# Shrinking the segment ring from five to four, with separate buffers for the first block's rows and a later weight load

A Trainium2 kernel in raw Bass, reviewed for correctness before it was run.

## The reference

~~~python
import numpy as np
import jax
import jax.numpy as jnp
def _softmax(x, axis=-1):
    return jax.nn.softmax(x, axis=axis)
def _gelu(x):
    return jax.nn.gelu(x, approximate=True)
def _silu(x):
    return jax.nn.silu(x)
def _sigmoid(x):
    return jax.nn.sigmoid(x)
def _layernorm(x, axis=-1, eps=1e-05):
    m = jnp.mean(x, axis=axis, keepdims=True)
    v = jnp.var(x, axis=axis, keepdims=True)
    return (x - m) / jnp.sqrt(v + eps)
def _scatter_add(tgt, idx, src, axis=0):
    return tgt.at[idx].add(src)
def _segment_sum(src, seg, n):
    return jax.ops.segment_sum(src, seg, n)
kernel_name = 'mk_gnn_resnorm_d1_gnn_r8_1375a5'
def setup_inputs(seed: int=0):
    np.random.seed(seed)
    _w = jnp.asarray
    def _rec_inputs():
        import jax
        import jax.numpy as jnp
        _gk = jax.random.key(seed)
        x = -0.000202 + 1 * jax.random.normal(jax.random.fold_in(_gk, 1), (6250, 128), jnp.float32)
        _s = jax.random.randint(jax.random.fold_in(_gk, 2), (50000,), 0, 6250, jnp.int32)
        _d = jax.random.randint(jax.random.fold_in(_gk, 3), (50000,), 0, 6250, jnp.int32)
        _loop = jnp.arange(6250, dtype=jnp.int32)
        src = jnp.concatenate([_s, _d, _loop])
        dst = jnp.concatenate([_d, _s, _loop])
        _o = jnp.argsort(dst, stable=True)
        src = src[_o]
        dst = dst[_o]
        edge_type_40 = jax.random.randint(jax.random.fold_in(_gk, 13), (106250,), 0, 40, jnp.int32)
        return (x, src, dst, edge_type_40)
    x, src, dst, edge_type_40 = _rec_inputs()
    def _L0_gnn_setup():
        import jax, jax.numpy as jnp
        import numpy as np
        N, E, D, R = (6250, 200000, 128, 40)
        DIFFUSION_STEPS = 1
        key = jax.random.key(seed)
        ks = jax.random.split(key, 8)
        return {'h': jax.random.normal(ks[0], (N, D), dtype=jnp.float32), 'rFeatures': jax.random.normal(ks[1], (R, D), dtype=jnp.float32), 'relation_weights': jax.random.normal(ks[2], (R, D, D), dtype=jnp.float32) * (1.0 / np.sqrt(D)), 'loop_weight': jax.random.normal(ks[3], (D, D), dtype=jnp.float32) * (1.0 / np.sqrt(D)), 'norm': jax.random.uniform(ks[4], (N, 1), dtype=jnp.float32), 'edge_src': jax.random.randint(ks[5], (E,), 0, N, dtype=jnp.int32), 'edge_dst': jax.random.randint(ks[6], (E,), 0, N, dtype=jnp.int32), 'edge_type': jax.random.randint(ks[7], (E,), 0, R, dtype=jnp.int32)}
    _L0_gnn_all = _L0_gnn_setup()
    _L0_gnn_in = {k: v for k, v in _L0_gnn_all.items() if k in ('rFeatures', 'relation_weights', 'loop_weight')}
    del _L0_gnn_all
    return {'x': x, 'src': src, 'dst': dst, 'edge_type_40': edge_type_40, 'L0_gnn_rFeatures': _L0_gnn_in['rFeatures'], 'L0_gnn_relation_weights': _L0_gnn_in['relation_weights'], 'L0_gnn_loop_weight': _L0_gnn_in['loop_weight']}
def reference(x, src, dst, edge_type_40, L0_gnn_rFeatures, L0_gnn_relation_weights, L0_gnn_loop_weight):
    import jax
    import jax.numpy as jnp
    def _L0_gnn_ref(h, rFeatures, relation_weights, loop_weight, norm, edge_src, edge_dst, edge_type):
        import jax, jax.numpy as jnp
        import numpy as np
        N, E, D, R = (6250, 200000, 128, 40)
        DIFFUSION_STEPS = 1
        n, d = h.shape
        r = relation_weights.shape[0]
        seg = edge_dst.astype(jnp.int32) * r + edge_type.astype(jnp.int32)
        for _ in range(DIFFUSION_STEPS):
            S = jax.ops.segment_sum(h[edge_src], seg, num_segments=n * r).reshape(n, r, d)
            cnt = jax.ops.segment_sum(jnp.ones(edge_src.shape, h.dtype), seg, num_segments=n * r).reshape(n, r)
            agg = jnp.einsum('nrd,rdf->nf', S, relation_weights) + cnt @ rFeatures
            h = agg * norm
        h = jax.nn.relu(h + h @ loop_weight)
        return h
    deg = jnp.maximum(jax.ops.segment_sum(jnp.ones(dst.shape, jnp.float32), dst, num_segments=6250), 1.0)
    deg_isqrt = deg ** (-0.5)
    x = _layernorm(x + _L0_gnn_ref(x, L0_gnn_rFeatures, L0_gnn_relation_weights, L0_gnn_loop_weight, deg_isqrt[:, None], src, dst, edge_type_40), axis=-1)
    return x
_drawn_inputs = setup_inputs
def setup_inputs(seed=0):
    import zlib
    import numpy as np
    out = dict(_drawn_inputs(seed))
    spreads = {}
    factors = {}
    for name, (base, spread) in spreads.items():
        noise = np.random.default_rng([zlib.crc32(name.encode()), seed]).standard_normal(out[name].shape)
        drawn = base * np.exp(spread * noise) if base else spread * noise
        out[name] = jnp.asarray(drawn.astype(out[name].dtype))
    for name, factor in factors.items():
        out[name] = (out[name] * factor).astype(out[name].dtype)
    return out
~~~

## The kernel before

This version passed the check below.

~~~python
from contextlib import ExitStack
import concourse.bass as bass
from concourse import mybir
ALU = mybir.AluOpType
AX = mybir.AxisListType
F32 = mybir.dt.float32
BF16 = mybir.dt.bfloat16
FP16 = mybir.dt.float16
I32 = mybir.dt.int32
F32R = mybir.dt.float32r
P = 128
N, E, D, R = 6250, 106250, 128, 40
EPS = 1e-05
BANK = 512
BLOCK = P
BLOCKS = -(-N // BLOCK)
LAST_ROWS = N - (BLOCKS - 1) * BLOCK
TPB = 17
TILES = BLOCKS * TPB
FULL = E // P
REST = E - FULL * P
assert TILES * P >= E
WIN = 12
COLS = R + 1
SEGS = 5
SEG = BLOCK + WIN
AHEAD = 5
COLS_T = TILES + TPB
POS = 20
POS_LOAD = 4
ROUND_SHIFT = 10
ROUND_MULT = -(-(1 << ROUND_SHIFT) // SEGS)
assert all(b * ROUND_MULT >> ROUND_SHIFT == b // SEGS for b in range(BLOCKS + 1))
HOTS = 9
HALF = 8
HALVES = [range(0, HALF), range(HALF, TPB)]
BANKS = 6
REUSE = 5
assert AHEAD >= REUSE
PAIR = 2
assert HALF % PAIR == 0
SAFE = 10
SUMS_FROM = 12
SUMS_LATE = 10
LN_STEPS = 10
W_LOAD = 5
W_LOADS = R // W_LOAD + 1
EARLY = 2
CHECKS = 7
CLEARS = range(0, 1), range(1, 2)
G_NODES = 448
G_CHUNKS = BLOCKS * BLOCK // G_NODES
G_RELS = 4
G_GROUPS = R // G_RELS
G_SETUP = 2
G_STEPS = 3 + R + 3 * G_CHUNKS
assert G_CHUNKS * G_NODES == BLOCKS * BLOCK and G_GROUPS * G_RELS == R
ROWS = 50
XP = N // ROWS
CHUNK = 10
CHUNKS = ROWS // CHUNK
PARTS = 2
def bank_of(k):
    return k % BANKS
assert all(bank_of(k) != bank_of(n % TPB) for k in range(TPB) for n in range(k + 1, k + REUSE))
def hot_of(k):
    return HOTS - 1 if k == TPB - 1 else k % (HOTS - 1)
def build(nc, x, src_main, src_rest, dst_main, dst_rest, type_main, type_rest, r_features, relation_w, loop_w, out):
    with ExitStack() as ctx:
        def sb(name, shape, dt):
            return ctx.enter_context(nc.sbuf_tensor(name, shape, dt))
        def psum(name, shape, dt=F32):
            return ctx.enter_context(nc.psum_tensor(name, shape, dt))
        def sem(name):
            return ctx.enter_context(nc.semaphore(name))
        x_parts = nc.dram_tensor("x_parts", [N, PARTS * D], F32, kind="Internal").ap()
        w = sb("w", [P, COLS, D], F32)
        loop = sb("loop", [P, D], F32)
        ident = sb("ident", [P, P], F32)
        ones = sb("ones", [P, P], F32)
        src = sb("src", [P, COLS_T], I32)
        dst_f = sb("dst_f", [P, COLS_T], F32)
        typ_f = sb("typ_f", [P, COLS_T], F32)
        rel_f = sb("rel_f", [P, COLS_T], F32)
        key_f = sb("key_f", [P, COLS_T], F32)
        pos = sb("pos", [1, BLOCKS * POS], I32)
        iota = sb("iota", [P, R * WIN], FP16)
        ring = sb("ring", [P, COLS, SEGS * SEG], F32)
        flat = ring[:].rearrange("p r n -> p (r n)")
        def pieces():
            at = 0
            while True:
                cols = yield (flat[:, at - cols:at] if at else None)
                at += cols
        def in_ring():
            made = pieces()
            next(made)
            return made.send
        piece = in_ring()
        x_all = piece(ROWS * D)[0:XP]
        parts_all = piece(ROWS * PARTS * D)[0:XP].bitcast(F32R).rearrange("p (n c d) -> p n c d", c=PARTS, d=D)
        dst, typ = (piece(COLS_T).bitcast(I32) for _ in range(2))
        head, head_next, head_seg, head_off, head_gap, blk_i, rounds, pos_2d = (
            piece(POS)[0:BLOCKS].bitcast(I32) for _ in range(8))
        after = piece(TILES)
        whole = piece(TPB * D).rearrange("p (k d) -> p k d", d=D)
        iota_i = piece(R * WIN).bitcast(I32)
        zeros = sb("zeros", [P, COLS, WIN], F32)
        worst = sb("worst", [P, CHECKS], F32)
        broken = sb("broken", [P, CHECKS], F32)
        broken_sum = sb("broken_sum", [1, 1], F32)
        general = sb("general", [1, 4], I32)
        piece = in_ring()
        g_agg, g_cnt = piece(BLOCKS * BLOCK), piece(BLOCKS * BLOCK)
        g_rows, g_rows_t, g_msg, g_type = (piece(P) for _ in range(4))
        g_hot, g_mask, g_from = piece(G_NODES), piece(R), piece(G_CHUNKS)
        idx = [sb(f"idx{h}", [P, len(HALVES[h])], I32) for h in range(2)]
        rows = sb("rows", [P, TPB, PARTS, D], F32R)
        hot = sb("hot", [P, HOTS, R * WIN], F32R)
        hot_node = sb("hot_node", [P, TPB, WIN], BF16)
        hot_type = sb("hot_type", [P, TPB, P], BF16)
        agg_sb = sb("agg_sb", [P, BLOCK], F32)
        cnt_sb = sb("cnt_sb", [P, BLOCK], F32)
        deg = sb("deg", [P, 1], F32)
        deg_root = sb("deg_root", [P, 1], F32)
        var_eps = sb("var_eps", [P, 1], F32)
        var_root = sb("var_root", [P, 1], F32)
        norm = sb("norm", [P, 1], F32)
        h_sb = sb("h_sb", [P, D], F32)
        x_blk = sb("x_blk", [P, D], F32)
        y_sb = sb("y_sb", [P, D], F32)
        y_sum = sb("y_sum", [P, 1], F32)
        mean = sb("mean", [P, 1], F32)
        y_mid = sb("y_mid", [P, D], F32)
        y_sq = sb("y_sq", [P, D], F32)
        rstd = sb("rstd", [P, 1], F32)
        out_sb = sb("out_sb", [P, D], F32)
        banks = [psum(f"win_ps{b}", [P, BANK]) for b in range(BANKS)]
        win_ps = [b[:, 0:COLS * WIN].rearrange("p (r n) -> p r n", n=WIN) for b in banks]
        agg_ps = psum("agg_ps", [P, BLOCK])
        fin_ps = psum("fin_ps", [P, D + 1])
        g_prod_ps = banks[5]
        g_turn_ps, g_agg_ps, g_cnt_ps = (
            banks[b][:, 0:n] for b, n in ((2, P), (3, G_NODES), (4, G_NODES)))
        broken_ps = fin_ps[0:1, 0:CHECKS]
        lo_ps = banks[0:2]
        x_loaded = [sem(f"x_loaded{c}") for c in range(CHUNKS)]
        edges_loaded = sem("edges_loaded")
        heads_loaded = sem("heads_loaded")
        w_loaded = sem("w_loaded")
        loop_loaded = sem("loop_loaded")
        loop_done = sem("loop_done")
        padded = sem("padded")
        iota_done = sem("iota_done")
        const_done = sem("const_done")
        split_act = sem("split_act")
        split_dve = sem("split_dve")
        first_high = sem("first_high")
        first_split = sem("first_split")
        parts_stored = sem("parts_stored")
        meta = sem("meta")
        lo_spread = sem("lo_spread")
        pos_done = sem("pos_done")
        pos_ready = sem("pos_ready")
        ring_zero = sem("ring_zero")
        broken_done = sem("broken_done")
        broken_summed = sem("broken_summed")
        path_known = sem("path_known")
        g_idx = sem("g_idx")
        g_gathered = sem("g_gathered")
        g_turned = sem("g_turned")
        g_copied = sem("g_copied")
        g_products = sem("g_products")
        g_step = sem("g_step")
        g_parts = sem("g_parts")
        idx_loaded = [sem(f"idx_loaded{h}") for h in range(2)]
        gathered = [sem(f"gathered{k}") for k in range(TPB)]
        types_ready = sem("types_ready")
        hot_ready = sem("hot_ready")
        tile_done = sem("tile_done")
        copied = sem("copied")
        added = sem("added")
        merged = sem("merged")
        cleared = sem("cleared")
        sums_done = sem("sums_done")
        agg_ready = sem("agg_ready")
        fin_done = sem("fin_done")
        ln = sem("ln")
        rooted = sem("rooted")
        x_blk_loaded = sem("x_blk_loaded")
        stored = sem("stored")
        def at_least(eng, s, v):
            if not isinstance(v, int) or v > 0:
                eng.wait_ge(s, v)
        def known(i, low):
            return not isinstance(i, int) or i >= low
        def seg_start(eng, block):
            if isinstance(block, int):
                return block % SEGS * SEG
            return eng.snap((block % SEGS) * SEG, min_val=0, max_val=(SEGS - 1) * SEG)
        def clear_ring(copy, segs):
            for s in segs:
                copy(ring[:, :, s * SEG:s * SEG + WIN], zeros[:])
                ins = copy(ring[:, :, s * SEG + BLOCK:(s + 1) * SEG], zeros[:])
            ins.then_inc(ring_zero, 1)
        def window(eng, regs, i, k):
            if k % POS_LOAD == 0:
                n = min(POS_LOAD, TPB - k)
                at = i * POS + k
                eng.load(regs[k:k + n], pos[0:1, at:at + n] if isinstance(i, int) else pos[0:1, bass.ds(at, n)])
            return eng.snap(regs[k], min_val=0, max_val=SEGS * SEG - WIN)
        def path(eng, in_order, in_general):
            eng.wait_ge(path_known, 1)
            which = eng.alloc_register(f"path_{eng.engine.name}")
            eng.load(which, general[0:1, 0:1])
            with eng.If_eq(which, 0):
                in_order()
            with eng.Else():
                in_general()
        def g_tiles(tile):
            def loop_on(eng):
                tile(0)
                with eng.Fori(1, TILES) as t:
                    tile(t)
            return loop_on
        def column(t):
            return slice(t, t + 1) if isinstance(t, int) else bass.ds(t, 1)
        def nodes(c):
            return slice(c * BLOCK, (c + 1) * BLOCK) if isinstance(c, int) else bass.ds(c * BLOCK, BLOCK)
        def g_finish(eng, step):
            step(3, False, False, False, True)
            with eng.Fori(4, BLOCKS + 1) as i:
                step(i, False, False, False, True)
            for i in range(BLOCKS + 1, BLOCKS + 3):
                step(i, False, False, False, True)
        block = ctx.enter_context(nc.Block())
        @block.sync
        def _(sp):
            for h, ks in enumerate(HALVES):
                sp.dma_start(idx[h][:], src_main[:, ks[0]:ks[-1] + 1]).then_inc(idx_loaded[h], 16)
            for t, main in ((dst, dst_main), (typ, type_main), (src, src_main)):
                sp.dma_start(t[:, 0:FULL], main).then_inc(edges_loaded, 16)
            sp.wait_ge(padded, 1)
            for t, rest in ((src, src_rest), (dst, dst_rest), (typ, type_rest)):
                sp.dma_start(t[0:REST, FULL:FULL + 1], rest).then_inc(edges_loaded, 16)
            x_v = x.rearrange("(p n) d -> p n d", n=ROWS)
            for c in range(CHUNKS):
                n = slice(c * CHUNK, (c + 1) * CHUNK)
                sp.dma_start(x_all.rearrange("p (n d) -> p n d", d=D)[:, n], x_v[:, n]).then_inc(x_loaded[c], 16)
            sp.dma_start(loop[:], loop_w).then_inc(loop_loaded, 16)
            parts_v = x_parts.rearrange("(p n) c -> p n c", n=ROWS)
            for c in range(CHUNKS):
                n = slice(c * CHUNK, (c + 1) * CHUNK)
                sp.wait_ge(split_dve, c + 1)
                sp.dma_start(parts_v[:, n], parts_all[:, n].rearrange("p n c d -> p n (c d)").bitcast(F32)).then_inc(
                    parts_stored, 16)
            sp.wait_ge(pos_done, 1)
            sp.dma_start(pos[:].rearrange("o (b k) -> o b k", k=POS)[:, :, 0:TPB], pos_2d[:, 0:TPB]).then_inc(pos_ready, 16)
            sp.wait_ge(edges_loaded, 6 * 16)
            def load_indices(i):
                for h, ks in enumerate(HALVES):
                    for k in ks:
                        sp.wait_ge(gathered[k], i * 16)
                    t = i * TPB + ks[0]
                    sp.dma_start(idx[h][:], src[:, t:t + len(ks)] if isinstance(i, int) else src[
                        :, bass.ds(t, len(ks))]).then_inc(idx_loaded[h], 16)
            load_indices(1)
            w_v = relation_w.rearrange("r d f -> d r f")
            for r in range(0, R, W_LOAD):
                sp.dma_start(w[:, r:r + W_LOAD, :], w_v[:, r:r + W_LOAD]).then_inc(w_loaded, 16)
            sp.wait_ge(const_done, 1)
            sp.dma_start(w[0:R, R, :], r_features).then_inc(w_loaded, 16)
            sp.dma_start(x_blk[:], x[0:P, :]).then_inc(x_blk_loaded, 16)
            def in_order():
                with sp.Fori(2, BLOCKS) as i:
                    load_indices(i)
            def g_load(t):
                if isinstance(t, int):
                    sp.wait_ge(idx_loaded[0], 2 * 16)
                else:
                    sp.wait_ge(g_step, t * G_STEPS + G_SETUP)
                sp.dma_start(idx[0][:, 0:1], src[:, column(t)]).then_inc(g_idx, 16)
            path(sp, in_order, lambda: g_tiles(g_load)(sp))
        @block.gpsimd
        def _(pool):
            nc.gpsimd.memset(src[:, FULL:], 0)
            nc.gpsimd.memset(typ[:, FULL:], 0)
            nc.gpsimd.memset(dst[:, FULL:], N).then_inc(padded, 1)
            nc.gpsimd.memset(head, N)
            nc.gpsimd.memset(head_next, N).then_inc(padded, 1)
            nc.gpsimd.memset(w[:, R, :], 0.0)
            nc.gpsimd.memset(ones[:], 1.0)
            nc.gpsimd.memset(ident[:], 0.0).then_inc(const_done, 1)
            nc.gpsimd.iota(iota_i, pattern=[[1, R * WIN]], base=0, channel_multiplier=0)
            nc.gpsimd.iota(blk_i, pattern=[[0, POS]], base=0, channel_multiplier=1).then_inc(iota_done, 1)
            pool.wait_ge(const_done, 1)
            nc.gpsimd.affine_select(out=ident[:], in_=ident[:], compare_op=ALU.not_equal, fill=1.0, base=0,
                                    pattern=[[-1, P]], channel_multiplier=1).then_inc(const_done, 1)
            for h, ks in enumerate(HALVES):
                pool.wait_ge(idx_loaded[h], 16)
                for k in ks:
                    pool.indirect_dma_start(
                        whole[:, k], None, x,
                        bass.IndirectOffsetOnAxis(ap=idx[h][:, k - ks[0]:k - ks[0] + 1], axis=0)).then_inc(gathered[k], 16)
            nc.gpsimd.memset(hot_type[:, :, R:], 0.0).then_inc(const_done, 1)
            pool.wait_ge(const_done, 2)
            pool.wait_ge(loop_loaded, 16)
            nc.gpsimd.tensor_tensor(loop[:], loop[:], ident[:], ALU.add).then_inc(loop_done, 1)
            free = [pool.alloc_register(f"free{h}") for h in range(2)]
            def gathers(i):
                for h, ks in enumerate(HALVES):
                    pool.wait_ge(idx_loaded[h], (i + 1) * 16)
                    pool.wait_ge(tile_done, free[h])
                    pool.reg_add(free[1 - h], free[h], len(HALVES[1 - h]))
                    for k in ks:
                        pool.indirect_dma_start(
                            rows[:, k].rearrange("p c d -> p (c d)").bitcast(F32), None, x_parts,
                            bass.IndirectOffsetOnAxis(ap=idx[h][:, k - ks[0]:k - ks[0] + 1], axis=0),
                        ).then_inc(gathered[k], 16)
            def in_order():
                pool.wait_ge(parts_stored, CHUNKS * 16)
                pool.reg_mov(free[0], HALF)
                with pool.Fori(1, BLOCKS) as i:
                    gathers(i)
            def g_gather():
                pool.indirect_dma_start(g_rows, None, x, bass.IndirectOffsetOnAxis(ap=idx[0][:, 0:1], axis=0)).then_inc(
                    g_gathered, 16)
            def in_general():
                pool.wait_ge(g_step, G_SETUP)
                pool.wait_ge(g_idx, 16)
                g_gather()
                want, then = (pool.alloc_register(f"g_want{n}") for n in range(2))
                pool.reg_mov(then, 2 * 16)
                with pool.Fori(1, TILES):
                    pool.reg_mov(want, then)
                    pool.wait_ge(g_idx, want)
                    pool.reg_add(then, want, 16)
                    g_gather()
            path(pool, in_order, in_general)
        @block.scalar
        def _(act):
            act.wait_ge(padded, 2)
            for t, skip in ((head, 0), (head_next, 1)):
                whole_blocks, more = divmod(FULL - skip, TPB)
                act.dma_start(t[0:whole_blocks, 0:TPB], dst_main[0, skip:skip + whole_blocks * TPB].rearrange(
                    "(b k) -> b k", k=TPB)).then_inc(heads_loaded, 16)
                act.dma_start(t[whole_blocks:whole_blocks + 1, 0:more], dst_main[
                    0:1, skip + whole_blocks * TPB:FULL]).then_inc(heads_loaded, 16)
                act.dma_start(t[whole_blocks:whole_blocks + 1, more:more + 1], dst_rest[0:1, :]).then_inc(heads_loaded, 16)
            for c in range(CHUNKS):
                n = slice(c * CHUNK, (c + 1) * CHUNK)
                m = slice(c * CHUNK * D, (c + 1) * CHUNK * D)
                act.wait_ge(x_loaded[c], 16)
                nc.scalar.copy(parts_all[:, n, 0, :], x_all[:, m].rearrange("p (n d) -> p n d", d=D)).then_inc(
                    split_act, 1)
            for ks in HALVES:
                for k in ks:
                    act.wait_ge(gathered[k], 16)
                at = slice(ks[0], ks[-1] + 1)
                nc.scalar.copy(rows[:, at, 0], whole[:, at]).then_inc(first_high, 1)
            regs = [act.alloc_register(f"act_pos{k}") for k in range(TPB)]
            def step(i, tiles, sums, late, fin):
                if tiles and isinstance(i, int):
                    act.wait_ge(pos_ready, 16)
                for k in range(TPB):
                    if tiles:
                        t = i * TPB + k
                        if k == 0:
                            if isinstance(i, int) and i == 0:
                                act.wait_ge(ring_zero, len(CLEARS))
                            if known(i, 1):
                                act.wait_ge(cleared, i)
                        start = window(act, regs, i, k)
                        act.wait_ge(tile_done, t + 1)
                        at_least(act, copied, t)
                        nc.scalar.copy(ring[:, :, bass.ds(start + 1, WIN - 1)],
                                       win_ps[bank_of(k)][:, :, 1:WIN]).then_inc(copied, 1)
                    if late and k == 8:
                        c = i - 2
                        if known(i, 3):
                            act.wait_ge(merged, i - 2)
                        at_least(act, fin_done, c)
                        if not tiles or not known(i, 3):
                            act.wait_ge(copied, min(i, BLOCKS) * TPB)
                            act.wait_ge(added, min(i, BLOCKS) * TPB)
                        s = seg_start(act, c)
                        nc.scalar.copy(cnt_sb[:], ring[:, R, bass.ds(s, BLOCK)] if not isinstance(s, int) else
                                       ring[:, R, s:s + BLOCK]).then_inc(agg_ready, 1)
                    if late and k == SUMS_LATE - 1:
                        act.wait_ge(sums_done, i - 1)
                        nc.scalar.copy(agg_sb[:], agg_ps[:]).then_inc(agg_ready, 1)
                    if fin:
                        c = i - 3
                        if k == 5:
                            act.wait_ge(ln, c * LN_STEPS + 1)
                            nc.scalar.sqrt(deg_root[:], deg[:]).then_inc(rooted, 1)
                        if k == 10 and known_less(i, BLOCKS + 2):
                            act.wait_ge(ln, c * LN_STEPS + 4)
                            nxt = x[(c + 1) * P:min((c + 2) * P, N), :] if isinstance(c, int) else x[
                                bass.ds((c + 1) * P, P), :]
                            act.dma_start(x_blk[0:nxt.shape[0], :], nxt).then_inc(x_blk_loaded, 16)
                        if k == 12:
                            act.wait_ge(ln, c * LN_STEPS + 8)
                            nc.scalar.sqrt(var_root[:], var_eps[:]).then_inc(rooted, 1)
                        if k == 16:
                            act.wait_ge(ln, (c + 1) * LN_STEPS)
                            to = out[c * P:min((c + 1) * P, N), :] if isinstance(c, int) else out[bass.ds(c * P, P), :]
                            act.dma_start(to, out_sb[0:to.shape[0], :]).then_inc(stored, 16)
            def known_less(i, high):
                return not isinstance(i, int) or i < high
            def g_turn(t):
                act.wait_ge(g_turned, t + 1)
                nc.scalar.copy(g_rows_t, g_turn_ps).then_inc(g_copied, 1)
            def g_finish_step(i, tiles, sums, late, fin):
                c = i - 3
                act.wait_ge(g_step, G_SETUP + TILES * G_STEPS)
                at_least(act, fin_done, c)
                nc.scalar.copy(cnt_sb[:], g_cnt[:, nodes(c)]).then_inc(agg_ready, 1)
                act.wait_ge(sums_done, c + 1)
                nc.scalar.copy(agg_sb[:], agg_ps[:]).then_inc(agg_ready, 1)
                step(i, tiles, sums, late, fin)
            def in_general():
                g_tiles(g_turn)(act)
                g_finish(act, g_finish_step)
            def in_order():
                act.wait_ge(parts_stored, CHUNKS * 16)
                act.wait_ge(pos_ready, 16)
                act.wait_ge(first_split, len(HALVES))
                clear_ring(nc.scalar.copy, CLEARS[1])
                run(act, step)
            path(act, in_order, in_general)
            act.wait_ge(stored, BLOCKS * 16)
        @block.vector
        def _(dve):
            done = [0]
            def chain(ins):
                done[0] += 1
                ins.then_inc(meta, 1)
                dve.wait_ge(meta, done[0])
            nc.vector.memset(zeros[:], 0.0)
            dve.wait_ge(iota_done, 1)
            nc.vector.tensor_copy(iota[:], iota_i)
            dve.wait_ge(edges_loaded, 6 * 16)
            nc.vector.tensor_copy(typ_f[:], typ)
            chain(nc.vector.tensor_copy(dst_f[:], dst))
            def split_x(chunks):
                for c in chunks:
                    n = slice(c * CHUNK, (c + 1) * CHUNK)
                    dve.wait_ge(split_act, c + 1)
                    nc.vector.tensor_tensor(
                        parts_all[:, n, 1, :], x_all[:, c * CHUNK * D:(c + 1) * CHUNK * D].rearrange("p (n d) -> p n d", d=D),
                        parts_all[:, n, 0, :].bitcast(F32), ALU.subtract).then_inc(split_dve, 1)
            split_x(range(EARLY))
            dve.wait_ge(lo_spread, 1)
            half = COLS_T // 2
            for b in range(2):
                c = slice(b * half, (b + 1) * half)
                ins = nc.vector.tensor_tensor(rel_f[:, c], dst_f[:, c], lo_ps[b][:, 0:half], ALU.subtract)
            chain(ins)
            chain(nc.vector.scalar_tensor_tensor(out=key_f[:], in0=typ_f[:], scalar=float(WIN), in1=rel_f[:],
                                                 op0=ALU.mult, op1=ALU.add))
            split_x(range(EARLY, CHUNKS))
            def split_first(h):
                at = slice(HALVES[h][0], HALVES[h][-1] + 1)
                dve.wait_ge(first_high, h + 1)
                nc.vector.tensor_tensor(rows[:, at, 1], whole[:, at], rows[:, at, 0].bitcast(F32), ALU.subtract).then_inc(
                    first_split, 1)
            split_first(0)
            first = half - 1
            nc.vector.tensor_tensor(after[:, 0:first], dst_f[:, 0:first], lo_ps[0][:, 1:half], ALU.subtract)
            chain(nc.vector.tensor_tensor(after[:, first:TILES], dst_f[:, first:TILES],
                                          lo_ps[1][:, 0:TILES - first], ALU.subtract))
            chain(nc.vector.memset(worst[:], 0.0))
            nc.vector.tensor_reduce(worst[:, 0:1], rel_f[:, 0:TILES], AX.X, ALU.min)
            nc.vector.tensor_reduce(worst[:, 1:2], after, AX.X, ALU.max)
            dve.wait_ge(heads_loaded, 6 * 16)
            tiles = slice(0, TPB)
            nc.vector.tensor_scalar(head_seg[:, tiles], head[:, tiles], 7, None, ALU.arith_shift_right)
            nc.vector.tensor_scalar(head_off[:, tiles], head[:, tiles], BLOCK - 1, None, ALU.bitwise_and)
            chain(nc.vector.tensor_tensor(head_gap[:, tiles], head_next[:, tiles], head[:, tiles], ALU.subtract))
            nc.vector.tensor_reduce(worst[0:BLOCKS, 2:3], head_gap[:, tiles], AX.X, ALU.max)
            nc.vector.tensor_copy(worst[0:1, 3:4], head[0:1, 0:1])
            chain(nc.vector.tensor_tensor(rounds[:, tiles], head_seg[:, tiles], blk_i[:, tiles], ALU.subtract))
            nc.vector.tensor_reduce(worst[0:BLOCKS, 4:5], rounds[:, tiles], AX.X, ALU.max)
            nc.vector.tensor_reduce(worst[0:BLOCKS, 5:6], rounds[:, tiles], AX.X, ALU.min)
            chain(nc.vector.tensor_reduce(worst[0:BLOCKS, 6:7], rounds[:, SAFE:TPB], AX.X, ALU.min))
            for n, (op, limit) in enumerate(((ALU.is_lt, 0), (ALU.is_gt, 0), (ALU.is_gt, WIN - 1), (ALU.is_gt, WIN - 1),
                                             (ALU.is_gt, 1), (ALU.is_lt, -1), (ALU.is_lt, 0))):
                ins = nc.vector.tensor_scalar(broken[:, n:n + 1], worst[:, n:n + 1], float(limit), None, op)
            ins.then_inc(broken_done, 1)
            dve.wait_ge(broken_summed, 1)
            chain(nc.vector.reduce_sum(broken_sum[:], broken_ps, AX.X))
            nc.vector.tensor_copy(general[0:1, 0:1], broken_sum[:]).then_inc(path_known, 1)
            nc.vector.scalar_tensor_tensor(out=head_off[:, tiles], in0=head_seg[:, tiles], scalar=float(SEG),
                                           in1=head_off[:, tiles], op0=ALU.mult, op1=ALU.add)
            chain(nc.vector.tensor_scalar(rounds[:, tiles], head_seg[:, tiles], float(ROUND_MULT), None, ALU.mult))
            chain(nc.vector.tensor_scalar(rounds[:, tiles], rounds[:, tiles], ROUND_SHIFT, None, ALU.arith_shift_right))
            nc.vector.scalar_tensor_tensor(out=pos_2d[:, tiles], in0=rounds[:, tiles], scalar=-float(SEGS * SEG),
                                           in1=head_off[:, tiles], op0=ALU.mult, op1=ALU.add).then_inc(pos_done, 1)
            regs = [dve.alloc_register(f"dve_pos{k}") for k in range(TPB)]
            def one_hot(t, buffer):
                nc.vector.tensor_scalar(hot[:, buffer], iota[:], key_f[:, column(t)], None, ALU.is_equal).then_inc(
                    hot_ready, 1)
            def one_hot_types(i, h):
                ks, t = HALVES[h], i * TPB + HALVES[h][0]
                n = len(ks)
                ts = slice(t, t + n) if isinstance(t, int) else bass.ds(t, n)
                at = slice(ks[0], ks[0] + n)
                nc.vector.tensor_tensor(
                    hot_node[:, at], iota[:, 0:WIN].unsqueeze(1).to_broadcast([P, n, WIN]),
                    rel_f[:, ts].unsqueeze(2).to_broadcast([P, n, WIN]), ALU.is_equal)
                nc.vector.tensor_tensor(
                    hot_type[:, at, 0:R], iota[:, 0:R].unsqueeze(1).to_broadcast([P, n, R]),
                    typ_f[:, ts].unsqueeze(2).to_broadcast([P, n, R]), ALU.is_equal).then_inc(types_ready, 1)
            def finish(c, k):
                if k == 3:
                    dve.wait_ge(fin_done, c + 1)
                    nc.vector.tensor_scalar(deg[:], fin_ps[:, D:D + 1], 1.0, None, ALU.max).then_inc(ln, 1)
                if k == 6:
                    dve.wait_ge(rooted, 2 * c + 1)
                    nc.vector.reciprocal(norm[:], deg_root[:]).then_inc(ln, 1)
                if k == 7:
                    dve.wait_ge(ln, c * LN_STEPS + 2)
                    nc.vector.tensor_scalar(h_sb[:], fin_ps[:, 0:D], norm[:], 0.0, ALU.mult, ALU.max).then_inc(ln, 1)
                if k == 8:
                    dve.wait_ge(ln, c * LN_STEPS + 3)
                    dve.wait_ge(x_blk_loaded, (c + 1) * 16)
                    nc.vector.tensor_tensor(y_sb[:], h_sb[:], x_blk[:], ALU.add).then_inc(ln, 1)
                if k == 9:
                    dve.wait_ge(ln, c * LN_STEPS + 4)
                    nc.vector.reduce_sum(y_sum[:], y_sb[:], AX.X).then_inc(ln, 1)
                    dve.wait_ge(ln, c * LN_STEPS + 5)
                    nc.vector.tensor_scalar(mean[:], y_sum[:], 1.0 / D, None, ALU.mult).then_inc(ln, 1)
                if k == 10:
                    dve.wait_ge(ln, c * LN_STEPS + 6)
                    nc.vector.tensor_scalar(y_mid[:], y_sb[:], mean[:], None, ALU.subtract).then_inc(ln, 1)
                if k == 11:
                    dve.wait_ge(ln, c * LN_STEPS + 7)
                    nc.vector.tensor_tensor_reduce(out=y_sq[:], in0=y_mid[:], in1=y_mid[:], scale=1.0 / D, scalar=EPS,
                                                   op0=ALU.mult, op1=ALU.add, accum_out=var_eps[:]).then_inc(ln, 1)
                if k == 13:
                    dve.wait_ge(rooted, 2 * c + 2)
                    nc.vector.reciprocal(rstd[:], var_root[:]).then_inc(ln, 1)
                if k == 14:
                    dve.wait_ge(ln, c * LN_STEPS + 9)
                    at_least(dve, stored, c * 16)
                    nc.vector.tensor_scalar(out_sb[:], y_mid[:], rstd[:], None, ALU.mult).then_inc(ln, 1)
            def merge(i, tiles):
                dve.wait_ge(added, i * TPB + SAFE if tiles else BLOCKS * TPB)
                if not tiles:
                    dve.wait_ge(copied, BLOCKS * TPB)
                head, tail = seg_start(dve, i - 1), seg_start(dve, i - 2)
                nc.vector.tensor_tensor(
                    ring[:, :, bass.ds(head, WIN)], ring[:, :, bass.ds(head, WIN)],
                    ring[:, :, bass.ds(tail + BLOCK, WIN)], ALU.add).then_inc(merged, 1)
            def clear(i):
                if known(i, 3):
                    dve.wait_ge(merged, i - 2)
                    dve.wait_ge(sums_done, i - 2)
                    dve.wait_ge(agg_ready, 2 * (i - 2))
                old = seg_start(dve, i - 3)
                nc.vector.tensor_copy(ring[:, :, bass.ds(old, WIN)], zeros[:])
                nc.vector.tensor_copy(ring[:, :, bass.ds(old + BLOCK, WIN)], zeros[:]).then_inc(cleared, 1)
            def step(i, tiles, sums, late, fin):
                c = i - 3
                for k in range(TPB):
                    if sums and known(i, 2) and k == SAFE:
                        merge(i, tiles)
                    if tiles:
                        t = i * TPB + k
                        if k == 4:
                            one_hot_types(i, 1)
                        if k == 8:
                            clear(i)
                        if k == 13:
                            one_hot_types(i + 1, 0)
                        one_hot(t + AHEAD, hot_of((k + AHEAD) % TPB))
                        start = window(dve, regs, i, k)
                        dve.wait_ge(copied, t + 1)
                        at_least(dve, added, t)
                        if k == 0 and known(i, 1):
                            dve.wait_ge(cleared, i)
                        a = ring[:, :, bass.ds(start, 1)]
                        nc.vector.tensor_tensor(a, a, win_ps[bank_of(k)][:, :, 0:1], ALU.add).then_inc(added, 1)
                    if fin:
                        finish(c, k)
            def in_order():
                one_hot_types(0, 0)
                for t in range(AHEAD):
                    one_hot(t, hot_of(t))
                split_first(1)
                dve.wait_ge(parts_stored, CHUNKS * 16)
                dve.wait_ge(pos_ready, 16)
                dve.wait_ge(first_split, len(HALVES))
                clear_ring(nc.vector.tensor_copy, CLEARS[0])
                dve.wait_ge(ring_zero, len(CLEARS))
                run(dve, step)
            def g_tile(t):
                n = [t * G_STEPS + G_SETUP]
                def then(ins):
                    n[0] = n[0] + 1
                    ins.then_inc(g_step, 1)
                    dve.wait_ge(g_step, n[0])
                then(nc.vector.tensor_scalar(g_mask, iota[:, 0:R], typ_f[:, column(t)], None, ALU.is_equal))
                then(nc.vector.tensor_scalar(g_type, iota[:, 0:P], typ_f[:, column(t)], None, ALU.is_equal))
                then(nc.vector.tensor_scalar(g_from, iota[:, 0:G_CHUNKS], -float(G_NODES), dst_f[:, column(t)], ALU.mult,
                                             ALU.add))
                for r in range(R):
                    if r % G_RELS == 0:
                        dve.wait_ge(g_products, t * G_GROUPS + r // G_RELS + 1)
                    product = g_prod_ps[:, r % G_RELS * D:(r % G_RELS + 1) * D]
                    if r == 0:
                        then(nc.vector.tensor_scalar(g_msg, product, g_mask[:, 0:1], None, ALU.mult))
                    else:
                        then(nc.vector.scalar_tensor_tensor(out=g_msg, in0=product, scalar=g_mask[:, r:r + 1], in1=g_msg,
                                                            op0=ALU.mult, op1=ALU.add))
                for q in range(G_CHUNKS):
                    then(nc.vector.tensor_scalar(g_hot, iota[:, 0:G_NODES], g_from[:, q:q + 1], None, ALU.is_equal))
                    dve.wait_ge(g_parts, t * G_CHUNKS + q + 1)
                    at = slice(q * G_NODES, (q + 1) * G_NODES)
                    then(nc.vector.tensor_tensor(g_agg[:, at], g_agg[:, at], g_agg_ps, ALU.add))
                    then(nc.vector.tensor_tensor(g_cnt[:, at], g_cnt[:, at], g_cnt_ps, ALU.add))
            def in_general():
                split_first(1)
                dve.wait_ge(parts_stored, CHUNKS * 16)
                dve.wait_ge(pos_ready, 16)
                dve.wait_ge(first_split, len(HALVES))
                nc.vector.memset(g_agg, 0.0).then_inc(g_step, 1)
                nc.vector.memset(g_cnt, 0.0).then_inc(g_step, 1)
                dve.wait_ge(g_step, G_SETUP)
                g_tiles(g_tile)(dve)
                g_finish(dve, step)
            path(dve, in_order, in_general)
        @block.tensor
        def _(pe):
            pe.wait_ge(meta, 1)
            pe.wait_ge(const_done, 2)
            half = COLS_T // 2
            for b in range(2):
                ins = nc.tensor.matmul(lo_ps[b][:, 0:half], ones[0:1, :], dst_f[0:1, b * half:(b + 1) * half],
                                       start=True, stop=True)
            ins.then_inc(lo_spread, 1)
            pe.wait_ge(broken_done, 1)
            nc.tensor.matmul(broken_ps, ones[:, 0:1], broken[:], start=True, stop=True).then_inc(broken_summed, 1)
            pe.wait_ge(const_done, 3)
            def tile(i, k):
                t = i * TPB + k
                if k % PAIR == 0:
                    if k in (0, HALF):
                        pe.wait_ge(types_ready, 2 * i + 1 + k // HALF)
                    pair = range(k, min(k + PAIR, TPB))
                    last = i * TPB + pair[-1]
                    if known(last, REUSE):
                        pe.wait_ge(added, last - REUSE + 1)
                    else:
                        pe.wait_ge(hot_ready, last + 1)
                    for n in pair:
                        nc.tensor.matmul(banks[bank_of(n)][:, R * WIN:COLS * WIN], hot_type[:, n], hot_node[:, n],
                                         start=True, stop=True)
                if known(i, 1):
                    pe.wait_ge(gathered[k], (i + 1) * 16)
                else:
                    pe.wait_ge(first_split, 1 if k < HALF else 2)
                for part in range(PARTS):
                    ins = nc.tensor.matmul(banks[bank_of(k)][:, 0:R * WIN], rows[:, k, part, :], hot[:, hot_of(k)],
                                           start=False, stop=(part == PARTS - 1), skip_group_check=True)
                ins.then_inc(tile_done, 1)
            def relations(slot, seg):
                rs = range(COLS * slot // slots, COLS * (slot + 1) // slots)
                for r in rs:
                    ins = nc.tensor.matmul(agg_ps[:], w[:, r, :], ring[:, r, bass.ds(seg, BLOCK)], start=(r == 0),
                                           stop=(r == COLS - 1))
                if COLS - 1 in rs:
                    ins.then_inc(sums_done, 1)
            slots = TPB - SUMS_FROM + SUMS_LATE
            def step(i, tiles, sums, late, fin):
                if late:
                    last_seg = seg_start(pe, i - 2)
                if sums:
                    seg = seg_start(pe, i - 1)
                for k in range(TPB):
                    if tiles:
                        tile(i, k)
                    if fin and k == 2:
                        c = i - 3
                        pe.wait_ge(agg_ready, 2 * (c + 1))
                        at_least(pe, ln, (c - 1) * LN_STEPS + 3)
                        if isinstance(c, int) and c == 0:
                            pe.wait_ge(loop_done, 1)
                        nc.tensor.matmul(fin_ps[:, D:D + 1], cnt_sb[:], ones[:, 0:1], start=True, stop=True)
                        nc.tensor.matmul(fin_ps[:, 0:D], agg_sb[:], loop[:], start=True, stop=True).then_inc(fin_done, 1)
                    if late and k < SUMS_LATE:
                        relations(TPB - SUMS_FROM + k, last_seg)
                    if sums and k >= SUMS_FROM:
                        if k == SUMS_FROM:
                            if known(i, 2):
                                pe.wait_ge(merged, i - 1)
                            else:
                                pe.wait_ge(added, i * TPB + SAFE)
                                pe.wait_ge(w_loaded, W_LOADS * 16)
                            at_least(pe, agg_ready, 2 * (i - 1))
                        relations(k - SUMS_FROM, seg)
            def g_tile(t):
                pe.wait_ge(g_gathered, (t + 1) * 16)
                nc.tensor.transpose(g_turn_ps, g_rows, ident[:]).then_inc(g_turned, 1)
                pe.wait_ge(g_copied, t + 1)
                for j in range(G_GROUPS):
                    at_least(pe, g_step, t * G_STEPS + G_SETUP + 3 + j * G_RELS)
                    nc.tensor.matmul(g_prod_ps[:], g_rows_t,
                                     w[:, j * G_RELS:(j + 1) * G_RELS, :].rearrange("p r f -> p (r f)"),
                                     start=True, stop=True).then_inc(g_products, 1)
                for q in range(G_CHUNKS):
                    pe.wait_ge(g_step, t * G_STEPS + G_SETUP + 3 + R + 3 * q + 1)
                    nc.tensor.matmul(g_agg_ps, g_msg, g_hot, start=True, stop=True)
                    nc.tensor.matmul(g_cnt_ps, g_type, g_hot, start=True, stop=True).then_inc(g_parts, 1)
            def g_finish_step(i, tiles, sums, late, fin):
                c = i - 3
                pe.wait_ge(g_step, G_SETUP + TILES * G_STEPS)
                at_least(pe, agg_ready, 2 * c)
                nc.tensor.matmul(agg_ps[:], w[:, R, :], g_cnt[:, nodes(c)], start=True, stop=False)
                nc.tensor.matmul(agg_ps[:], ident[:], g_agg[:, nodes(c)], start=False, stop=True).then_inc(sums_done, 1)
                step(i, tiles, sums, late, fin)
            def in_general():
                pe.wait_ge(w_loaded, W_LOADS * 16)
                g_tiles(g_tile)(pe)
                g_finish(pe, g_finish_step)
            path(pe, lambda: run(pe, step), in_general)
def run(eng, step):
    for i in range(4):
        step(i, True, i >= 1, i >= 2, i >= 3)
    with eng.Fori(4, BLOCKS) as i:
        step(i, True, True, True, True)
    for i in range(BLOCKS, BLOCKS + 3):
        step(i, False, i < BLOCKS + 1, i < BLOCKS + 2, True)
_OUT = (N, D)
def kernel(x, src, dst, edge_type_40, L0_gnn_rFeatures, L0_gnn_relation_weights, L0_gnn_loop_weight):
    import numpy as np
    import concourse.bacc as bacc
    from concourse.bass_utils import run_bass_kernel_spmd
    nc = bacc.Bacc("TRN2", target_bir_lowering=False, num_devices=1)
    arrays = {"x": np.ascontiguousarray(x)}
    for name, a in (("src", src), ("dst", dst), ("type", edge_type_40)):
        a = np.asarray(a)
        arrays[f"{name}_main"] = np.ascontiguousarray(a[:FULL * P].reshape(FULL, P).T)
        arrays[f"{name}_rest"] = np.ascontiguousarray(a[FULL * P:].reshape(REST, 1))
    arrays["r_features"] = np.ascontiguousarray(L0_gnn_rFeatures)
    arrays["relation_w"] = np.ascontiguousarray(L0_gnn_relation_weights)
    arrays["loop_w"] = np.ascontiguousarray(L0_gnn_loop_weight)
    args = [nc.dram_tensor(k, a.shape, mybir.dt.from_np(a.dtype), kind="ExternalInput").ap() for k, a in arrays.items()]
    out = nc.dram_tensor("out", _OUT, F32, kind="ExternalOutput").ap()
    build(nc, *args, out)
    r = run_bass_kernel_spmd(nc, [arrays], core_ids=[0])
    return r.results[0]["out"]
~~~

## The change

The change cuts the SBUF ring of node segments from five to four by clearing a segment in the step that finishes its sums, and it shifts the relation-sum slots to match. The space pays for `first_rows`, which holds the first block's split rows, so the gathers for block 1 can start without waiting for any tile of block 0. The raw first gather moves into the still unused weight tensor `w`, and the weights are loaded after that gather has been split. Block 1's indices come straight from `src_main`, which takes the full `src` load off the start-up path.

~~~diff
--- before.py
+++ after.py
@@ -21,9 +21,9 @@
 REST = E - FULL * P
 assert TILES * P >= E
 WIN = 12
 COLS = R + 1
-SEGS = 5
+SEGS = 4
 SEG = BLOCK + WIN
 AHEAD = 5
 COLS_T = TILES + TPB
 POS = 20
@@ -39,10 +39,10 @@
 assert AHEAD >= REUSE
 PAIR = 2
 assert HALF % PAIR == 0
 SAFE = 10
-SUMS_FROM = 12
-SUMS_LATE = 10
+SUMS_FROM = 13
+SUMS_LATE = 12
 LN_STEPS = 10
 W_LOAD = 5
 W_LOADS = R // W_LOAD + 1
 EARLY = 2
@@ -102,9 +102,8 @@
         dst, typ = (piece(COLS_T).bitcast(I32) for _ in range(2))
         head, head_next, head_seg, head_off, head_gap, blk_i, rounds, pos_2d = (
             piece(POS)[0:BLOCKS].bitcast(I32) for _ in range(8))
         after = piece(TILES)
-        whole = piece(TPB * D).rearrange("p (k d) -> p k d", d=D)
         iota_i = piece(R * WIN).bitcast(I32)
         zeros = sb("zeros", [P, COLS, WIN], F32)
         worst = sb("worst", [P, CHECKS], F32)
         broken = sb("broken", [P, CHECKS], F32)
@@ -115,8 +114,10 @@
         g_rows, g_rows_t, g_msg, g_type = (piece(P) for _ in range(4))
         g_hot, g_mask, g_from = piece(G_NODES), piece(R), piece(G_CHUNKS)
         idx = [sb(f"idx{h}", [P, len(HALVES[h])], I32) for h in range(2)]
         rows = sb("rows", [P, TPB, PARTS, D], F32R)
+        first_rows = sb("first_rows", [P, TPB, PARTS, D], F32R)
+        whole = w[:, 0:TPB, :]
         hot = sb("hot", [P, HOTS, R * WIN], F32R)
         hot_node = sb("hot_node", [P, TPB, WIN], BF16)
         hot_type = sb("hot_type", [P, TPB, P], BF16)
         agg_sb = sb("agg_sb", [P, BLOCK], F32)
@@ -145,8 +146,9 @@
         broken_ps = fin_ps[0:1, 0:CHECKS]
         lo_ps = banks[0:2]
         x_loaded = [sem(f"x_loaded{c}") for c in range(CHUNKS)]
         edges_loaded = sem("edges_loaded")
+        src_loaded = sem("src_loaded")
         heads_loaded = sem("heads_loaded")
         w_loaded = sem("w_loaded")
         loop_loaded = sem("loop_loaded")
         loop_done = sem("loop_done")
@@ -237,12 +239,12 @@
         @block.sync
         def _(sp):
             for h, ks in enumerate(HALVES):
                 sp.dma_start(idx[h][:], src_main[:, ks[0]:ks[-1] + 1]).then_inc(idx_loaded[h], 16)
-            for t, main in ((dst, dst_main), (typ, type_main), (src, src_main)):
+            for t, main in ((dst, dst_main), (typ, type_main)):
                 sp.dma_start(t[:, 0:FULL], main).then_inc(edges_loaded, 16)
             sp.wait_ge(padded, 1)
-            for t, rest in ((src, src_rest), (dst, dst_rest), (typ, type_rest)):
+            for t, rest in ((dst, dst_rest), (typ, type_rest)):
                 sp.dma_start(t[0:REST, FULL:FULL + 1], rest).then_inc(edges_loaded, 16)
             x_v = x.rearrange("(p n) d -> p n d", n=ROWS)
             for c in range(CHUNKS):
                 n = slice(c * CHUNK, (c + 1) * CHUNK)
@@ -255,23 +257,26 @@
                 sp.dma_start(parts_v[:, n], parts_all[:, n].rearrange("p n c d -> p n (c d)").bitcast(F32)).then_inc(
                     parts_stored, 16)
             sp.wait_ge(pos_done, 1)
             sp.dma_start(pos[:].rearrange("o (b k) -> o b k", k=POS)[:, :, 0:TPB], pos_2d[:, 0:TPB]).then_inc(pos_ready, 16)
-            sp.wait_ge(edges_loaded, 6 * 16)
             def load_indices(i):
                 for h, ks in enumerate(HALVES):
                     for k in ks:
                         sp.wait_ge(gathered[k], i * 16)
                     t = i * TPB + ks[0]
-                    sp.dma_start(idx[h][:], src[:, t:t + len(ks)] if isinstance(i, int) else src[
+                    sp.dma_start(idx[h][:], src_main[:, t:t + len(ks)] if isinstance(i, int) else src[
                         :, bass.ds(t, len(ks))]).then_inc(idx_loaded[h], 16)
             load_indices(1)
+            sp.dma_start(src[:, 0:FULL], src_main).then_inc(src_loaded, 16)
+            sp.dma_start(src[0:REST, FULL:FULL + 1], src_rest).then_inc(src_loaded, 16)
+            sp.wait_ge(first_split, len(HALVES))
             w_v = relation_w.rearrange("r d f -> d r f")
             for r in range(0, R, W_LOAD):
                 sp.dma_start(w[:, r:r + W_LOAD, :], w_v[:, r:r + W_LOAD]).then_inc(w_loaded, 16)
             sp.wait_ge(const_done, 1)
             sp.dma_start(w[0:R, R, :], r_features).then_inc(w_loaded, 16)
             sp.dma_start(x_blk[:], x[0:P, :]).then_inc(x_blk_loaded, 16)
+            sp.wait_ge(src_loaded, 2 * 16)
             def in_order():
                 with sp.Fori(2, BLOCKS) as i:
                     load_indices(i)
             def g_load(t):
@@ -309,19 +314,21 @@
             free = [pool.alloc_register(f"free{h}") for h in range(2)]
             def gathers(i):
                 for h, ks in enumerate(HALVES):
                     pool.wait_ge(idx_loaded[h], (i + 1) * 16)
-                    pool.wait_ge(tile_done, free[h])
-                    pool.reg_add(free[1 - h], free[h], len(HALVES[1 - h]))
+                    if known(i, 2):
+                        pool.wait_ge(tile_done, free[h])
+                        pool.reg_add(free[1 - h], free[h], len(HALVES[1 - h]))
                     for k in ks:
                         pool.indirect_dma_start(
                             rows[:, k].rearrange("p c d -> p (c d)").bitcast(F32), None, x_parts,
                             bass.IndirectOffsetOnAxis(ap=idx[h][:, k - ks[0]:k - ks[0] + 1], axis=0),
                         ).then_inc(gathered[k], 16)
             def in_order():
                 pool.wait_ge(parts_stored, CHUNKS * 16)
-                pool.reg_mov(free[0], HALF)
-                with pool.Fori(1, BLOCKS) as i:
+                gathers(1)
+                pool.reg_mov(free[0], TPB + HALF)
+                with pool.Fori(2, BLOCKS) as i:
                     gathers(i)
             def g_gather():
                 pool.indirect_dma_start(g_rows, None, x, bass.IndirectOffsetOnAxis(ap=idx[0][:, 0:1], axis=0)).then_inc(
                     g_gathered, 16)
@@ -356,9 +363,9 @@
             for ks in HALVES:
                 for k in ks:
                     act.wait_ge(gathered[k], 16)
                 at = slice(ks[0], ks[-1] + 1)
-                nc.scalar.copy(rows[:, at, 0], whole[:, at]).then_inc(first_high, 1)
+                nc.scalar.copy(first_rows[:, at, 0], whole[:, at]).then_inc(first_high, 1)
             regs = [act.alloc_register(f"act_pos{k}") for k in range(TPB)]
             def step(i, tiles, sums, late, fin):
                 if tiles and isinstance(i, int):
                     act.wait_ge(pos_ready, 16)
@@ -439,9 +446,9 @@
                 dve.wait_ge(meta, done[0])
             nc.vector.memset(zeros[:], 0.0)
             dve.wait_ge(iota_done, 1)
             nc.vector.tensor_copy(iota[:], iota_i)
-            dve.wait_ge(edges_loaded, 6 * 16)
+            dve.wait_ge(edges_loaded, 4 * 16)
             nc.vector.tensor_copy(typ_f[:], typ)
             chain(nc.vector.tensor_copy(dst_f[:], dst))
             def split_x(chunks):
                 for c in chunks:
@@ -462,9 +469,9 @@
             split_x(range(EARLY, CHUNKS))
             def split_first(h):
                 at = slice(HALVES[h][0], HALVES[h][-1] + 1)
                 dve.wait_ge(first_high, h + 1)
-                nc.vector.tensor_tensor(rows[:, at, 1], whole[:, at], rows[:, at, 0].bitcast(F32), ALU.subtract).then_inc(
+                nc.vector.tensor_tensor(first_rows[:, at, 1], whole[:, at], first_rows[:, at, 0].bitcast(F32), ALU.subtract).then_inc(
                     first_split, 1)
             split_first(0)
             first = half - 1
             nc.vector.tensor_tensor(after[:, 0:first], dst_f[:, 0:first], lo_ps[0][:, 1:half], ALU.subtract)
@@ -553,13 +560,13 @@
                 nc.vector.tensor_tensor(
                     ring[:, :, bass.ds(head, WIN)], ring[:, :, bass.ds(head, WIN)],
                     ring[:, :, bass.ds(tail + BLOCK, WIN)], ALU.add).then_inc(merged, 1)
             def clear(i):
-                if known(i, 3):
-                    dve.wait_ge(merged, i - 2)
-                    dve.wait_ge(sums_done, i - 2)
-                    dve.wait_ge(agg_ready, 2 * (i - 2))
-                old = seg_start(dve, i - 3)
+                if known(i, 2):
+                    dve.wait_ge(merged, i - 1)
+                    dve.wait_ge(sums_done, i - 1)
+                    dve.wait_ge(agg_ready, 2 * (i - 2) + 1)
+                old = seg_start(dve, i - 2)
                 nc.vector.tensor_copy(ring[:, :, bass.ds(old, WIN)], zeros[:])
                 nc.vector.tensor_copy(ring[:, :, bass.ds(old + BLOCK, WIN)], zeros[:]).then_inc(cleared, 1)
             def step(i, tiles, sums, late, fin):
                 c = i - 3
@@ -569,9 +576,9 @@
                     if tiles:
                         t = i * TPB + k
                         if k == 4:
                             one_hot_types(i, 1)
-                        if k == 8:
+                        if k == 14:
                             clear(i)
                         if k == 13:
                             one_hot_types(i + 1, 0)
                         one_hot(t + AHEAD, hot_of((k + AHEAD) % TPB))
@@ -660,10 +667,11 @@
                 if known(i, 1):
                     pe.wait_ge(gathered[k], (i + 1) * 16)
                 else:
                     pe.wait_ge(first_split, 1 if k < HALF else 2)
+                from_rows = rows if known(i, 1) else first_rows
                 for part in range(PARTS):
-                    ins = nc.tensor.matmul(banks[bank_of(k)][:, 0:R * WIN], rows[:, k, part, :], hot[:, hot_of(k)],
+                    ins = nc.tensor.matmul(banks[bank_of(k)][:, 0:R * WIN], from_rows[:, k, part, :], hot[:, hot_of(k)],
                                            start=False, stop=(part == PARTS - 1), skip_group_check=True)
                 ins.then_inc(tile_done, 1)
             def relations(slot, seg):
                 rs = range(COLS * slot // slots, COLS * (slot + 1) // slots)
~~~

## The check

The check is the build for the chip, then a run in the instruction-level simulator with its race detector on. The run must end, and the outputs must be finite and agree with the reference within bounds. The ways it can end:

A. it passes
B. a data race: two accesses to the same memory (SBUF, PSUM or DRAM) that nothing orders, a PSUM bank conflict among them
C. a semaphore race: a wait that different increments can meet, or an increment or clear that is not ordered with a wait and can change what the wait sees
D. deadlock or hang: instructions wait on each other for ever, whether the build finds the cycle, the simulator stops, or the run times out
E. NaN or inf turns up in an output or on the way
F. wrong values: finite, but they differ from the reference by more than the check allows
G. a read of memory that was never written or still holds another tile's data, or an access out of bounds
H. the build refuses the kernel: no space, an operand or instruction that the hardware rules do not allow, or a check of the builder such as low-precision accumulation
I. the chip stops the program with an error

## The review, before the run

**Ring reuse (highest risk).** Step i's tiles write segments i-1, i and i+1, and from `SAFE` on only i and i+1. With `SEGS = 4`, segment i+2 occupies the slot of i-2, and `old = seg_start(dve, i - 2)` clears exactly that slot. Segment i-2 has three remaining readers.
- The tail read is `merge(i)` at k=10, which brings `merged` to i-1. The clear waits for i-1.
- The relation matmuls end at k=11 of step i, giving `sums_done` = i-1. The clear waits for i-1.
- The count copy at ACT k=8 raises `agg_ready` to 2(i-2)+1. The clear waits for exactly that.

The next writers wait `cleared >= i+1` at k=0 of step i+1, and `clear(i)` supplies that count. Clears 0 and 1 hit slots 2 and 3 with no reader, and slots 0 and 1 are cleared by `CLEARS`. Late sums on i-2 overlap writes to i-1, i and i+1 only, which are distinct modulo 4.

**Deadlock.** DVE waits at k=14. By then it has added tile 13, so PE has issued its k=11 relations. PE at k=13 waits for `merged` (DVE k=10) and `agg_ready >= 2(i-1)` (ACT k=11, which needs PE k=11). ACT at k=12 needs `ln` step 8 from DVE k=11. No cycle. In the drain, step 49 gives `merged` = 48 and step 50 gives `sums_done` = 49, as awaited.

**Slots.** `slots` = 17-13+12 = 16. Sums use 0..3 and late uses 4..15, so all 41 relations run once. ACT's `k == SUMS_LATE - 1` follows to 11.

**Space and indices.** The ring has 41·560 = 22960 columns. The scratch pieces need 6400+12800+1700+160+833+480 = 22373, and the general path 13558. Total SBUF is about 199 KB per partition, less than before. `ROUND_MULT` = 256 is exact, and the largest window start is 547, within the bound of 548.

**`whole` inside `w`.** The gathers write `w[:, 0:17]`; ACT reads it, then DVE, which increments `first_split`. SP's `sp.wait_ge(first_split, len(HALVES))` precedes every weight load. Both paths call `split_first(1)`, and nothing before it needs `w`, so SP cannot hang. The memset of column R is disjoint, and `const_done` orders it before the feature load.

**`first_rows` and `rows`.** Block 0 reads `first_rows` after `first_split`. `gathers(1)` fills `rows`, which has no earlier user, after `parts_stored`. From block 2, `free[0]` = 25 covers tiles 17..24, then 34, then 42, so each half is free before it is overwritten.

**Loads.** `edges_loaded` now gets four increments of 16, and DVE waits for 64. `src_loaded` gets two, and SP waits for 32 before either path reads `src`. The rest column still follows `padded`. `load_indices(1)` slices `src_main` up to column 34 of 830.

**Scratch under the ring.** Both `clear_ring` calls and the first clears follow `parts_stored`, `pos_ready` and `first_split`, so every start-up reader is finished.

**Uninitialised reads and numerics.** Windows and cleared edges cover every column that feeds an output row. Columns 118..127 of segment 48 hold finite leftovers for rows never stored. The arithmetic is unchanged.

**Least trust: `gathered[k]` for the second half.** `gathers(1)` no longer waits for tiles, so its increments to 32 are not formally ordered after ACT's `act.wait_ge(gathered[k], 16)` for k >= 8. For the first half, `path_known` orders them. The second gather starts only after SP saw 16 and reloaded `idx`, so only the first gather can meet that wait. `tile_done` already runs ahead of its waiter in the same monotone way. A smaller doubt is that `rows`, an F32R tensor, is now written only by DMA through an F32 view; those DMA writes were already in the accepted version.

Chances: A 0.83, B 0.04, C 0.05, D 0.02, E 0.01, F 0.02, G 0.01, H 0.02, I 0.00.

Forecast: A

## The result

The version passed the check.

## Which parts matter

Each of these was run through the same check:

- the change without its part at lines 241 to 268 (from `for t, main in ((dst, dst_main), (typ, type_main), (src, src_main)):`) of the kernel before: failed with a semaphore race ("SemaphoreRace: DVE (I-1700) waits for semaphore $105 edges_loaded >= 64, which can be met by SP (I-54) (incremented it to 16), SP (I-55) (incremented it to 32), SP (I-56) (incremented it to 48), SP (I-58) (incremented it to 64) and also by SP (I-56) (incremented it to 48), SP (I-58) (incremented it to 64), SP (I-59) (incremented it to 80), SP (I-60) (incremented it to 96): on hardware the wait may pass after either.")
- the change without its part at lines 360 to 466 (from `nc.scalar.copy(rows[:, at, 0], whole[:, at]).then_inc(first_high, 1)`) of the kernel before: deadlocked ("DeadlockException: Deadlock detected! / simulate(): machine quiescent with 7 timeline(s) still parked — deadlock: /   core 0 I-1700: parked on SemWait { wait: SyncWait { sync_type: semaphore, id: 105, ant_name: Some("edges_loaded"), wait_mode: sem_ge_imm, wait_value: Some(96), wait_reg: None }, receive_overhead_ns: 7 }")
- the change without its part at lines 557 to 665 (from `if known(i, 3):`) of the kernel before: read memory that it had not written, or went out of bounds ("RuntimeError: Attempt to read data for sbuf tensor rows (id: 25) accessed memory that's uninitialized")

## Why

**Semaphore count on the edge loads.** SP now issues four loads on `edges_loaded`, two main and two rest, and DVE waits for `4 * 16`. Two runs fix both sides of that number.

Without the part at lines 241 to 268, SP issued six loads against a wait for 64. The simulator reported a race because two different sets of increments can reach 64.

Without the part at lines 360 to 466, DVE kept the wait for 96. In code order, SP's four `edges_loaded` starts come before its first `sp.wait_ge(split_dve, c + 1)`, and no later line raises that semaphore. DVE's wait stands before `split_x`, the only source of `split_dve`. DVE is therefore parked at 96 with only 64 ever due, and SP parks behind it.

**Source of block 0's rows.** ACT and DVE split the first gather into `first_rows`, and `from_rows = rows if known(i, 1) else first_rows` sends PE there. Without the part at lines 557 to 665, PE read `rows` and the simulator refused it as uninitialised. Only block 0 fits that report, since later blocks wait `gathered[k]` for `(i + 1) * 16`, which follows a gather into `rows`.

**Four slots.** Segment i+2 takes the slot of i-2. `clear(i)` waits for its three remaining readers:
- `merged >= i - 1`, from the merge at k=10
- `sums_done >= i - 1`, from PE's k=11 relations
- `agg_ready >= 2 * (i - 2) + 1`, from ACT's count copy at k=8

The next writers wait `cleared` at k=0 of the following step. A move past the merge at k=10 is needed. At k=8 the new `merged` wait would stand on DVE before the merge that satisfies it, first at i=2, and DVE would block itself (not run). The old target `i - 3` is congruent to i+1 modulo 4, a slot that the tiles of step i may write (not run).

**Relation slots.** `slots` is 17-13+12 = 16. Sums use 0..3 and late uses 4..15, so each of the 41 relations runs once. The ACT copy at k=11 precedes PE's `agg_ready` wait at k=13.

**Scratch space.** The ring holds 41·560 = 22960 columns per partition. The start-up pieces need 22373. With `whole` still among them they would need 24549, which is over the end. In `w`, `whole` is protected by `sp.wait_ge(first_split, len(HALVES))` before every weight load. Dropping that wait alone would let the weights overwrite rows not yet split (not run).

**First gather into `rows`.** `rows` has no earlier user, so `gathers(1)` needs no `tile_done` wait. `free[0] = TPB + HALF` = 25 then covers tiles 0..24 before block 2's first half, followed by 34 and 42.

**The second half of `gathered[k]`.** SP reloads `idx[1]` only after seeing 16, and Pool's second gather waits for that reload. ACT's wait for 16 can therefore be met only by the first gather, and the detector accepted it.

**Not settled.** Each left-out part bundles several edits, and each run reports only its first failure. The third run stopped on `rows` and says nothing about the clear. The `first_split` and `src_loaded` waits, the slot constants and the `free` start value rest on the code and on the full version's pass. The runs show nothing about speed.

## On a chip

The pass does not show that the semaphore waits cover every same-engine hazard on silicon; the Trainium skill's page "VectorE: DVE Perf Modes" measured stale reads between consecutive Vector operations with no wait. In the changed code the ring merge and clear are guarded by the `added`, `merged` and `cleared` waits, but no chip run is shown.

## The review in hindsight

The forecast of A was right. The deciding step was listing the remaining readers of segment i-2 and matching each to one wait in `clear`: "The tail read is `merge(i)` at k=10, which brings `merged` to i-1. The clear waits for i-1." With the `cleared` wait at k=0 this closed the four-slot reuse, and the deadlock paragraph then found no cycle through the waits at k=14.

The count "`edges_loaded` now gets four increments of 16, and DVE waits for 64" is the pairing that two of the runs broke, one from each side. The line on `first_rows` is the pairing broken by the third.

Its least trusted place, the second half of `gathered[k]`, was closed in the same paragraph by the `idx` reload that SP orders after the first gather. The pass agrees.

One step was thinner than the rest: "Windows and cleared edges cover every column that feeds an output row" was stated without a count. The passing run supports it for these inputs.

## What to carry to other kernels

When a ring loses a slot, list every remaining reader and writer of the segment being recycled, match each to a wait that orders it before the clear, check that the next writers wait for the clear, and check that none of the clear's waits needs work that its own engine issues later. When loads leave a shared semaphore, change the count in every wait on it: here too low a wait was a race and too high a wait was a deadlock. When a first trip gets its own buffer, move the writers and the reader together, since leaving out the reader's part made it read memory that was never written.
